# A change to a kernel

A Trainium2 kernel in raw Bass. Each change is traced through the code before it is run; then its result is given, and at the end why.

## The inputs

From the reference program:

~~~python
kernel_name = 'mk_decoder_preln_d1_seqx_r8_8889a7'
~~~

The reference program's inputs, by name, type and shape:

~~~text
x: float32 [8, 256, 256]
ctx_2048: float32 [8, 1601, 256]
L0_attn_Wq: float32 [256, 2048]
L0_attn_Wk: float32 [256, 512]
L0_attn_Wv: float32 [256, 512]
L0_attn_Wo: float32 [2048, 256]
L0_xattn_q_w: float32 [256, 256]
L0_xattn_q_b: float32 [256]
L0_xattn_k_w: float32 [256, 256]
L0_xattn_k_b: float32 [256]
L0_xattn_v_w: float32 [256, 256]
L0_xattn_v_b: float32 [256]
L0_xattn_k_img_w: float32 [256, 256]
L0_xattn_k_img_b: float32 [256]
L0_xattn_v_img_w: float32 [256, 256]
L0_xattn_v_img_b: float32 [256]
L0_xattn_o_w: float32 [256, 256]
L0_xattn_o_b: float32 [256]
L0_xattn_norm_q_w: float32 [256]
L0_xattn_norm_k_w: float32 [256]
L0_xattn_norm_k_img_w: float32 [256]
L0_ffn_Wr: float32 [256, 8]
L0_ffn_Wg: float32 [8, 256, 256]
L0_ffn_Wu: float32 [8, 256, 256]
L0_ffn_Wd: float32 [8, 256, 256]
~~~

## The kernel

This version passes the check below. Parts that the changes do not touch are left out, as marked.

~~~python
import concourse.bass as bass
from concourse import mybir
from contextlib import ExitStack
F32 = mybir.dt.float32
BF16 = mybir.dt.bfloat16
F32R = mybir.dt.float32r
I32 = mybir.dt.int32
ALU = mybir.AluOpType
ACT = mybir.ActivationFunctionType
X_AXIS = mybir.AxisListType.X
P = 128
B, S, D = 8, 256, 256
NT = B * S // P
FT = D // P
LN_EPS, RMS_EPS = 1e-5, 1e-6
HQ, HKV, HD, WIN = 16, 4, 128, 64
NBLK = S // WIN
NSTEP = NBLK * 2
P_RING = 4
NH, XD = 16, 16
N_TXT, N_IMG = 1344, 257
NKEY = N_TXT + N_IMG
KT_TILES = -(-NKEY // P)
LAST = NKEY - (KT_TILES - 1) * P
MIX = N_TXT // P
HALF = N_TXT - MIX * P
NG = 4
XSTEP = NG * KT_TILES
PARTS = [(0, 0), (0, 1), (1, 0), (1, 1), (0, 2), (2, 0), (1, 2)]
KROWS = 16 * len(PARTS)
MAXN = N_TXT // 3
MAX_CHUNKS = [(0, MAXN), (MAXN, MAXN), (2 * MAXN, MAXN), (N_TXT, N_IMG)]
UNITS = 4 * 2 * len(MAX_CHUNKS)
XP_RING = 4
KW_RING = 3
CHUNKS = [(0, 2), (2, 4), (4, 6), (6, 8), (8, 10), (10, 11), (11, 13)]
NCH = len(CHUNKS)
MAX_WINDOWS = [(0, 11), (11, 23), (23, 35), (37, 49)]
K_STEPS = (20, 22, 24, 25, 27, 29, 30)
RMS_OPS = 12
VW = XD + 1
E, F = 8, 256
TG = 4
def kinds_of(t):
    return [(0, 0, P)] if t < MIX else [(0, 0, HALF), (1, HALF, P)] if t == MIX else [(1, 0, key_count(t))]
def chunk_of(t):
    return next((j, t - t0) for j, (t0, t1) in enumerate(CHUNKS) if t0 <= t < t1)
def v_slots(t):
    return (t,) if t < MIX else (MIX, MIX + 1) if t == MIX else (t + 1,)
def key_count(t):
    return LAST if t == KT_TILES - 1 else P
CONTEXT_EVENTS = [e for j, (t0, t1) in enumerate(CHUNKS) for e in [("ct", j)] + [("kv", t) for t in range(t0, t1)]]
EARLY = 9
def early_events():
    return [("xT", 2), ("q", 2)] + [(k, 2, i) for k, i in CONTEXT_EVENTS[:EARLY]]
def squares(e):
    return [("sq", e[1], t) for t in ((KT_TILES, KT_TILES + 1) if e[0] == "q" else (e[2],))]
def with_squares(events):
    return [x for e in events for x in [e] + (squares(e) if e[0] in ("q", "kv") else [])]
def attention_events(tail, prep, early):
    mid = {s: [] for s in range(XSTEP)}
    end = {s: [] for s in range(XSTEP)}
    late = {s: [] for s in range(XSTEP)}
    used = set()
    def use(s, e):
        mid[s] += [e]
        used.add(s)
    def context_event(s, e):
        end[s] += [e]
        if e[0] in ("q", "kv"):
            (mid[s + 1] if s + 1 < XSTEP else end[s]).extend(squares(e))
    def free_step(s):
        while s in used:
            s += 1
        used.add(s)
        return s
# ... lines 77 to 148 left out
def first_events():
    ev = [("ct", 1, 0), ("ct", 1, 1), ("kinds",), ("ln", 1)] + with_squares([("xT", 1), ("q", 1)])
    for j, (t0, t1) in enumerate(CHUNKS):
        ev += with_squares([("kv", 1, t) for t in range(t0, t1)])
        ev += [("ct", 1, j + 2)] if j + 2 < NCH else []
    ev += [("rms", k) for k in range(RMS_OPS)] + [("sc", j) for j in range(NCH + 1)] + [("qt",)]
# ... lines 155 to 166 left out
def last_events():
    return [("pv", -1, XSTEP - 1), ("oev", -1, NG - 1), ("otr", -1, NG - 1), ("atr", -1), ("oproj", -1),
            ("cs", B - 1), ("ca", NT - 2, NT)] + [("cr", NT - 2, NT, k) for k in range(RMS_OPS)] + \
           [("cw", B - 1), ("cT", B - 1)]
MISC = ("cT", "xT", "q", "ct", "kv", "qt", "kt", "mpost", "otr", "atr", "oproj")
TURNS = {
# ... lines 173 to 179 left out
MISC_BANKS = 5
FIRST_MX = next(i for i, e in enumerate(TURNS["first"]) if e[0] == "mx")
def misc_slots(turn):
    k = 0
    for i, e in enumerate(TURNS[turn]):
        if e[0] in MISC:
            yield k % MISC_BANKS if turn == "first" and i < FIRST_MX else 0
            k += 1
        else:
            yield None
MISC_COUNT = {name: sum(m == 0 for m in misc_slots(name)) for name in TURNS}
FIRST_COUNT = [sum(m == i for m in misc_slots("first")) for i in range(MISC_BANKS)]
# ... lines 192 to 210 left out
def decoder_layer(nc, a, out):
    ctx = ExitStack()
    with ctx:
        def sb(name, shape, dt=F32, stack=ctx):
            return stack.enter_context(nc.sbuf_tensor(name, shape, dt))
        def sem(name):
            return ctx.enter_context(nc.semaphore(name))
        X = sb("X", [P, NT, D])
        ident = sb("ident", [P, P])
        identb = sb("identb", [P, P], BF16)
        stats = sb("stats", [P, NT, 6])
# ... lines 222 to 227 left out
        pair = [ctx.enter_context(nc.psum_tensor(f"pair{i}", [P, 2, 512], F32)) for i in range(2)]
        bank = [ctx.enter_context(nc.psum_tensor(f"bank{i}", [P, 512], F32)) for i in range(4)]
# ... lines 230 to 240 left out
        with ExitStack() as sa:
            XT = sb("XT", [P, FT, S], stack=sa)
            XN = sb("XN", [P, 2, D], stack=sa)
            XS = sb("XS", [P, 2, 6], stack=sa)
            XMV = sb("XMV", [P, 2, 2], stack=sa)
            XR = sb("XR", [P, 2], stack=sa)
            wq = sb("wq", [P, FT, HQ * HD], stack=sa)
            wk = sb("wk", [P, FT, HKV * HD], stack=sa)
            wv = sb("wv", [P, FT, HKV * HD], stack=sa)
            wo = sb("wo", [P, HQ, D], stack=sa)
            QT = sb("QT", [P, NBLK, HQ, WIN], stack=sa)
            KT = sb("KT", [P, HKV, S], stack=sa)
            VT = sb("VT", [P, HKV, S], stack=sa)
            V = sb("V", [P, 3, HKV * HD], stack=sa)
            PA = sb("PA", [P, P_RING, 512], stack=sa)
            PT = sb("PT", [P, 2, 512], stack=sa)
            OT = sb("OT", [P, HQ, S], stack=sa)
            maskf = sb("maskf", [P, 3, P], stack=sa)
            mask = sb("mask", [P, 3, 4, P], BF16, stack=sa)
            rowmax = sb("rowmax", [P, P_RING, 4], stack=sa)
# ... lines 261 to 263 left out
        with ExitStack() as sbk:
            kp = sb("kp", [P, 3, FT, NKEY], BF16, stack=sbk)
            kw = sb("kw", [P, KW_RING, FT, 2 * P], stack=sbk)
            qw = sb("qw", [P, FT, S], stack=sbk)
            qp = sb("qp", [P, 3, FT, S], BF16, stack=sbk)
            xn = sb("xn", [P, FT, D], stack=sbk)
            xT = sb("xT", [P, FT, S], stack=sbk)
            qraw = xn
            ctxT = sb("ctxT", [P, 2, FT, 2 * P], stack=sbk)
            Vc = sb("Vc", [P, KT_TILES + 1, NH, VW], stack=sbk)
            KS = sb("KS", [P, NG, 4, NKEY], BF16, stack=sbk)
            QS = sb("QS", [P, NG, 4, S], BF16, stack=sbk)
            PX = sb("PX", [P, XP_RING, 2, 512], stack=sbk)
            kindf = PX[0:2, :, :, :].rearrange("p a b n -> p (a b n)")[:, 0:NKEY]
            kind = PX[0:2, :, :, :].rearrange("p a b n -> p (a b n)")[:, 2048:2048 + (NKEY + 1) // 2].bitcast(BF16)[:, 0:NKEY]
            Osb = sb("Osb", [P, 2, S], stack=sbk)
            attn = sb("attn", [P, 2, D], stack=sbk)
            attnT = sb("attnT", [P, FT, S], stack=sbk)
            junk = sb("junk", [P, D], stack=sbk)
            oproj = sb("oproj", [P, 2, D], stack=sbk)
            sumsq = sb("sumsq", [P, KT_TILES + 2], stack=sbk)
            kq_rstd = sb("kq_rstd", [P, KT_TILES + 2], stack=sbk)
            xmax = sb("xmax", [P, 2, 4, 4], stack=sbk)
            m8 = sb("m8", [P, 2, 2, 4], stack=sbk)
            mneg = sb("mneg", [P, 2, 8], stack=sbk)
            mT = sb("mT", [8, S], BF16, stack=sbk)
            oinv = sb("oinv", [P, 2, 2, 4], stack=sbk)
            otmp = sb("otmp", [P, 2, 2, 64], stack=sbk)
        ahead.close()
        with ExitStack() as sc:
            XN3 = sb("XN3", [P, NT, D], stack=sc)
            XT3 = sb("XT3", [P, 2, FT, B * S], F32R, stack=sc)
            wr = sb("wr", [P, FT, E], stack=sc)
            tri = sb("tri", [P, E, E], stack=sc)
            w3 = sb("w3", [P, 2, 3, FT, F], stack=sc)
            wrp = sb("wrp", [P, 2, FT, P], F32R, stack=sc)
            logitT = sb("logitT", [E, B * S], stack=sc)
            w3p = sb("w3p", [P, 2, 2, 3, FT, F], F32R, stack=sc)
            logit = sb("logit", [P, NT, E], stack=sc)
            prob = sb("prob", [P, NT, E], stack=sc)
            beats = sb("beats", [P, NT, E, E], stack=sc)
            ties = sb("ties", [P, NT, E, E], stack=sc)
            rank = sb("rank", [P, NT, E], stack=sc)
            gate = sb("gate", [P, NT, E], stack=sc)
            top = sb("top", [P, NT], stack=sc)
            topsum = sb("topsum", [P, NT], stack=sc)
            silu = sb("silu", [P, 2, 512], stack=sc)
            hf = sb("hf", [P, 2, 512], stack=sc)
            hT = sb("hT", [P, 2, 2, FT, 512], F32R, stack=sc)
        chain = sem("chain")
        load_x = [sem(f"load_x{i}") for i in range(4)]
        load_const = sem("load_const")
        load_qkv = sem("load_qkv")
        load_o = sem("load_o")
        const_ready = sem("const_ready")
        xn_ready = sem("xn_ready")
        xt_made = sem("xt_made")
        xt_ready = sem("xt_ready")
        a_kv = sem("a_kv")
        a_kv_evac = sem("a_kv_evac")
        a_q = sem("a_q")
        a_q_evac = sem("a_q_evac")
        a_score = sem("a_score")
        a_negmax = sem("a_negmax")
        a_exp = sem("a_exp")
        a_norm = sem("a_norm")
        a_turned = sem("a_turned")
        a_pt = sem("a_pt")
        a_pv = sem("a_pv")
        a_o_evac = sem("a_o_evac")
        load_b = sem("load_b")
        load_kind = sem("load_kind")
        v_init = sem("v_init")
        zero_rows = sem("zero_rows")
        kind_ready = sem("kind_ready")
        kind_rows = sem("kind_rows")
        b_init = sem("b_init")
        ctx_loaded = sem("ctx_loaded")
        gone_ahead = sem("gone_ahead")
        misc_full = [sem(f"misc_full{i}") for i in range(MISC_BANKS)]
        misc_free = [sem(f"misc_free{i}") for i in range(MISC_BANKS)]
        b_xn = sem("b_xn")
        v_copied = sem("v_copied")
        sq_done = sem("sq_done")
        rms_step = sem("rms_step")
        scaled = sem("scaled")
        r1_done = sem("r1_done")
        k2_done = sem("k2_done")
        split_done = sem("split_done")
        kq_loaded = [sem(f"kq_loaded{g}") for g in range(NG)]
        smax_made = sem("smax_made")
        smax_done = sem("smax_done")
        mneg_ready = sem("mneg_ready")
        mT_ready = sem("mT_ready")
        m_rows = sem("m_rows")
        st_made = sem("st_made")
        exp_done = sem("exp_done")
        pv_done = sem("pv_done")
        o_evac = sem("o_evac")
        attn_part = sem("attn_part")
        x_added = sem("x_added")
        load_r = sem("load_r")
# ... lines 366 to 378 left out
        w_lo = sem("w_lo")
        c_h = sem("c_h")
        c_hhi = sem("c_hhi")
        c_hlo = sem("c_hlo")
        c_down = sem("c_down")
        c_down_evac = sem("c_down_evac")
        stored = sem("stored")
        A_KV = 8
        A_KV_EVAC = 10
        def a_kv_read(n):
            return 2 + (0, 1, 2, 3, 4, 6, 8, 9, 10)[n + 1]
        CTX_DMAS = 4
        KQ = 16 * 2 * len(PARTS)
        x_flat = a["x"].rearrange("b s d -> (b s) d")
        out_flat = out.rearrange("b s d -> (b s) d")
        block = ctx.enter_context(nc.Block())
        def misc_banks(pair, bank):
            return [bank[3][:, :]] + [pair[i][:, j, :] for i in range(2) for j in range(2)]
        def dve_link(eng):
            count = [0]
            def link(ins):
                count[0] += 1
                ins.then_inc(chain, 1)
                eng.wait_ge(chain, count[0])
            return link
        def inverse_root(eng, k, src, scale, eps, n, result):
            v, t, y = newton_v[:, 0:n], newton_t[:, 0:n], newton_y[:, 0:n].bitcast(F32)
            if k == 0:
                return eng.tensor_scalar(v, src, scale, eps, ALU.mult, ALU.add)
            if k == 1:
                return eng.tensor_single_scalar(newton_i[:, 0:n], v.bitcast(I32), 1, ALU.logical_shift_right)
            if k == 2:
                return eng.tensor_scalar(newton_y[:, 0:n], newton_i[:, 0:n], -1.0, float(0x5F3759DF), ALU.mult, ALU.add)
            if k % 3 == 0:
                return eng.scalar_tensor_tensor(out=t, in0=y, scalar=-0.5, in1=y, op0=ALU.mult, op1=ALU.mult)
            if k % 3 == 1:
                return eng.tensor_tensor(t, t, v, ALU.mult)
            return eng.scalar_tensor_tensor(out=result if k == RMS_OPS - 1 else y, in0=t, scalar=1.5, in1=y,
                                            op0=ALU.add, op1=ALU.mult)
        def norm_stats(eng):
            link = dve_link(eng)
            for t in range(NT):
                ins = eng.bn_aggr(meanvar[:, t, :], stats[:, t, :])
            link(ins)
            for k in range(RMS_OPS):
                link(inverse_root(eng, k, meanvar[:, :, 1], 1.0, LN_EPS, NT, rstd[:, :]))
            eng.sem_clear(chain)
        @block.sync
        def _(sp):
            for i in range(4):
                sp.dma_start(X[:, 4 * i:4 * i + 4, :],
                             x_flat[512 * i:512 * i + 512, :].rearrange("(t p) d -> p t d", p=P)).then_inc(load_x[i], 16)
            sp.dma_start(ident[:, :], a["c_ident"]).then_inc(load_const, 16)
            sp.dma_start(maskf[:, :, :], a["c_mask"]).then_inc(load_const, 16)
            for w, n in ((wk, "L0_attn_Wk"), (wq, "L0_attn_Wq"), (wv, "L0_attn_Wv")):
                sp.dma_start(w[:, :, :], a[n].rearrange("(f p) n -> p f n", p=P)).then_inc(load_qkv, 16)
            sp.dma_start(wo[:, :, :], a["L0_attn_Wo"].rearrange("(h p) n -> p h n", p=P)).then_inc(load_o, 16)
            def wt(name):
                return a[name].rearrange("(f p) n -> p f n", p=P)
            sp.dma_start(xq_w[:, :, :], wt("wT_q")).then_inc(load_b, 16)
            for i, s in enumerate(("", "_img")):
                sp.dma_start(xkv_w[i][:, :, 0:D], wt(f"wT_k{s}")).then_inc(load_b, 16)
                sp.dma_start(xkv_w[i][:, :, D:2 * D], wt(f"wT_v{s}")).then_inc(load_b, 16)
                sp.dma_start(xkv_b[i][:, 0:D], a[f"L0_xattn_k{s}_b"].partition_broadcast(P)).then_inc(load_b, 16)
                sp.dma_start(xkv_b[i][:, D:2 * D], a[f"L0_xattn_v{s}_b"].partition_broadcast(P)).then_inc(load_b, 16)
            sp.dma_start(xo_w[:, :, :], wt("wT_o")).then_inc(load_b, 16)
            sp.dma_start(xq_b[:, :], a["L0_xattn_q_b"].partition_broadcast(P)).then_inc(load_b, 16)
            sp.dma_start(xo_b[:, :], a["L0_xattn_o_b"].partition_broadcast(P)).then_inc(load_b, 16)
            for i, n in enumerate(("q", "k", "k_img")):
                for f in range(FT):
                    sp.dma_start(norm_w[:, i, f:f + 1],
                                 a[f"L0_xattn_norm_{n}_w"][f * P:(f + 1) * P].unsqueeze(1)).then_inc(load_b, 16)
            c_ = a["ctx_2048"]
            def load_ctx(c):
                cc = c_[bass.ds(c, 1)].rearrange("o k d -> (o k) d")
                sp.dma_start(ctxk[:, 0:MIX, :],
                             cc[N_IMG:N_IMG + MIX * P, :].rearrange("(t p) d -> p t d", p=P)).then_inc(ctx_loaded, 16)
                sp.dma_start(ctxk[0:HALF, MIX, :], cc[N_IMG + MIX * P:NKEY, :]).then_inc(ctx_loaded, 16)
                sp.dma_start(ctxk[HALF:P, MIX, :], cc[0:P - HALF, :]).then_inc(ctx_loaded, 16)
                sp.dma_start(ctxk[:, MIX + 1, :], cc[P - HALF:2 * P - HALF, :]).then_inc(ctx_loaded, 16)
                sp.dma_start(ctxk[0:LAST, MIX + 2, :], cc[2 * P - HALF:N_IMG, :]).then_inc(ctx_loaded, 16)
            def turn(name, b):
                c = b + 1
                events, place = numbered(name, b)
                for e, m, n in events:
                    if e[0] == "ctx":
                        m, n = place[("kt", NCH - 1)]
                        sp.wait_ge(misc_full[m], n + 1)
                        sp.sem_inc(gone_ahead, 1)
                        if name != "near":
                            load_ctx(c + 1)
                    elif e[0] in ("qp", "kq"):
                        g = e[1]
                        sp.wait_ge(split_done, (NCH + 1) * c + 1 if e[0] == "qp" else (NCH + 1) * (c + 1))
                        sp.sem_inc(gone_ahead, 1)
                        if name != "first":
                            sp.wait_ge(st_made, XSTEP * b + KT_TILES * (g + 1))
                            sp.sem_inc(gone_ahead, 1)
                        else:
                            sp.wait_ge(kind_ready, 1)
                        half, r = divmod(g, 2)
                        for i, (pk, pq) in enumerate(PARTS):
                            if e[0] == "kq":
                                sp.dma_start(KS[16 * i:16 * i + 16, g, :, :],
                                             kp[64 * r:64 * r + 64, pk, half, :]).then_inc(kq_loaded[g], 16)
                            if g or e[0] == "qp":
                                sp.dma_start(QS[16 * i:16 * i + 16, g, :, :],
                                             qp[64 * r:64 * r + 64, pq, half, :]).then_inc(kq_loaded[g], 16)
                    elif e[0] == "mpost":
                        g = e[1]
                        sp.wait_ge(mT_ready, NG * b + g + 1)
                        sp.sem_inc(gone_ahead, 1)
                        sp.dma_start(QS[KROWS:KROWS + 2, g % NG, :, :], mT[:, :]).then_inc(m_rows, 16)
            load_ctx(0)
            sp.wait_ge(a_kv_evac, 2 + A_KV_EVAC * B)
            sp.dma_start(kindf, a["c_kind"]).then_inc(load_kind, 16)
            sp.wait_ge(kind_ready, 1)
            sp.wait_ge(zero_rows, 1)
            for g in range(NG):
                for h in range(4):
                    sp.dma_start(KS[KROWS:KROWS + 2, g, h, :], kind).then_inc(kind_rows, 16)
            turn("first", -1)
            turn("head", 0)
            with sp.Fori(1, B - 2) as b:
                turn("body", b)
            turn("near", B - 2)
            for g in range(NG):
                sp.wait_ge(kq_loaded[g], KQ * B)
            sp.wait_ge(split_done, (NCH + 1) * B)
            sp.dma_start(wr[:, :, :], a["L0_ffn_Wr"].rearrange("(f p) n -> p f n", p=P)).then_inc(load_r, 16)
            sp.dma_start(tri[:, :, :], a["c_tri"]).then_inc(load_r, 16)
            def load_expert(e, i):
                for j, n in enumerate(("L0_ffn_Wg", "L0_ffn_Wu", "L0_ffn_Wd")):
                    sp.dma_start(w3[:, i, j, :, :],
                                 a[n][bass.ds(e, 1)].rearrange("o (f p) n -> p (o f) n", p=P)).then_inc(load_w[i], 16)
            load_expert(0, 0)
            load_expert(1, 1)
            turn("foot", B - 1)
            with sp.Fori(1, E // 2) as k:
                for i in range(2):
                    sp.wait_ge(w_lo, 2 * k + i - 1)
                    sp.sem_inc(gone_ahead, 1)
                    load_expert(2 * k + i, i)
            for g in range(TG):
                sp.wait_ge(c_down_evac, 2 + 2 * (TG * (E - 1) + g + 1))
                sp.dma_start(out_flat[512 * g:512 * g + 512, :].rearrange("(t p) d -> p t d", p=P),
                             X[:, 4 * g:4 * g + 4, :]).then_inc(stored, 16)
            sp.wait_ge(stored, 16 * TG)
        @block.tensor
        def _(pe):
            def turn_x(b):
                pe.wait_ge(xn_ready, b + 1)
                for f in range(FT):
                    for u in range(2):
                        mm = pe.transpose(pair[0][:, 0, f * S + u * P:f * S + (u + 1) * P], XN[:, u, f * P:(f + 1) * P],
                                          ident[:, :])
                mm.then_inc(xt_made, 1)
            pe.wait_ge(load_const, 32)
            turn_x(0)
            pe.wait_ge(load_qkv, 48)
            pe.wait_ge(const_ready, 1)
            def batch(b, last):
                pe.wait_ge(xt_ready, b + 1)
                def project(dst, w, head):
                    for f in range(FT):
                        mm = pe.matmul(dst, w[:, f, head * HD:(head + 1) * HD], XT[:, f, :],
                                       start=(f == 0), stop=(f == FT - 1))
                    return mm
                def kv_bank(n):
                    if n >= 2:
                        pe.wait_ge(a_kv_evac, A_KV_EVAC * b + a_kv_read(n - 2))
                    else:
                        pe.wait_ge(a_kv_evac, A_KV_EVAC * b + n + 1)
                    return bank[2 + n % 2]
                def kv_heads(k):
                    w = wk if k < 2 else wv
                    dst = kv_bank(k)
                    for u in range(2):
                        mm = project(dst[:, u * S:(u + 1) * S], w, 2 * (k % 2) + u)
                    mm.then_inc(a_kv, 1)
                def q_heads(k):
                    pe.wait_ge(a_q_evac, 8 * b + k + 1)
                    for u in range(2):
                        mm = project(bank[k % 2][:, u * S:(u + 1) * S], wq, 2 * k + u)
                    mm.then_inc(a_q, 1)
                def v_turn(t):
                    dst = kv_bank(4 + t)
                    pe.wait_ge(a_kv_evac, A_KV_EVAC * b + a_kv_read(3))
                    for g in range(HKV):
                        mm = pe.transpose(dst[:, g * P:(g + 1) * P], VT[:, g, t * P:(t + 1) * P], ident[:, :])
                    mm.then_inc(a_kv, 1)
                def output(t, heads):
                    if heads[0] == 0:
                        kv_bank(6 + t)
                        pe.wait_ge(a_o_evac, 2 + NSTEP * b + NSTEP // 2 * (t + 1))
                    for h in heads:
                        mm = pe.matmul(bank[2 + t][:, 0:D], OT[:, h, t * P:(t + 1) * P], wo[:, h, :],
                                       start=(h == 0), stop=(h == HQ - 1))
                    if heads[-1] == HQ - 1:
                        mm.then_inc(a_kv, 1)
                def scores(i):
                    blk, j = divmod(i, 2)
                    if i < 2:
                        pe.wait_ge(a_kv_evac, A_KV_EVAC * b + a_kv_read(1))
                        pe.wait_ge(a_q_evac, 2 + 8 * b + 4 * (j + 1))
                    pe.wait_ge(a_exp, NSTEP * b + i + 1)
                    sbank = pair[0][:, i % 2, :]
                    pe.matmul(sbank, identb[:, :], mask[:, (0, 1, 2, 1)[blk], :, :], start=True, stop=False,
                              skip_group_check=True)
                    if blk == 2:
                        spans = [(0, 128, 64), (64, 64, 64)]
                    else:
                        spans = [(0, 128 if blk == 3 else 0, 128)]
                    for gg in range(2):
                        g = 2 * j + gg
                        for p2 in range(2):
                            h = 4 * g + 2 * p2
                            for c, k0, n in spans:
                                o = (2 * gg + p2) * P + c
                                mm = pe.matmul(sbank[:, o:o + n], QT[:, blk, h:h + 2, :].rearrange("p h q -> p (h q)"),
                                               KT[:, g, k0:k0 + n], start=False, stop=True, skip_group_check=True)
                    mm.then_inc(a_score, 1)
                def turn_probs(i):
                    pe.wait_ge(a_norm, NSTEP * b + i + 1)
                    pe.wait_ge(a_pt, NSTEP * b + i + 1)
                    for q in range(4):
                        mm = pe.transpose(pair[1][:, i % 2, q * P:(q + 1) * P], PA[:, i % P_RING, q * P:(q + 1) * P],
                                          ident[:, :])
                    mm.then_inc(a_turned, 1)
                def values(i):
                    blk, j = divmod(i, 2)
                    if i == 0:
                        pe.wait_ge(a_kv_evac, A_KV_EVAC * b + a_kv_read(5))
                    pe.wait_ge(a_pt, 2 + NSTEP * b + i + 1)
                    pe.wait_ge(a_o_evac, NSTEP * b + i + 1)
                    for gg in range(2):
                        g = 2 * j + gg
                        mm = pe.matmul(bank[i % 2][:, gg * 256:(gg + 1) * 256], V[:, (0, 0, 2, 1)[blk], g * HD:(g + 1) * HD],
                                       PT[:, i % 2, gg * 256:(gg + 1) * 256], start=True, stop=True)
                    mm.then_inc(a_pv, 1)
                for k in range(4):
                    kv_heads(k)
                    q_heads(k)
                q_heads(4)
                v_turn(0)
                scores(0)
                q_heads(5)
                v_turn(1)
                for k in range(6, 8):
                    q_heads(k)
                pe.wait_ge(load_o, 16)
                for i in range(1, NSTEP + 3):
                    if i < NSTEP:
                        scores(i)
                    if 2 <= i < NSTEP + 2:
                        turn_probs(i - 2)
                    if i == NSTEP:
# ... lines 636 to 647 left out
            ST, SM, OB = pair, (bank[0], bank[1]), bank[2]
# ... lines 649 to 652 left out
            def turn(name, b):
                c = b + 1
                events, place = numbered(name, b)
                for e, m, n in events:
                    kind_, arg = e[0], e[1:]
                    MB = misc[m]
# ... lines 659 to 698 left out
                    elif kind_ == "otr":
                        bb, g = b + arg[0], arg[1]
                        pe.wait_ge(o_evac, 1 + NG * bb + g + 1)
                        for kd in range(2):
                            for qt in range(2):
                                o = (2 * kd + qt) * P
                                mm = pe.transpose(MB[:, o:o + P], Osb[:, kd, qt * P:(qt + 1) * P], ident[:, :])
                        mm.then_inc(misc_full[m], 1)
                    elif kind_ == "atr":
                        pe.wait_ge(attn_part, NG * b)
                        for f in range(FT):
                            for qt in range(2):
                                o = f * S + qt * P
                                mm = pe.transpose(MB[:, o:o + P], attn[:, qt, f * P:(f + 1) * P], ident[:, :])
                        mm.then_inc(misc_full[m], 1)
                    elif kind_ == "oproj":
# ... lines 715 to 719 left out
                    elif kind_ == "mpost":
                        pe.wait_ge(mneg_ready, NG * b + arg[0] + 1)
                        for qt in range(2):
                            mm = pe.transpose(MB[0:8, qt * P:(qt + 1) * P], mneg[:, qt, :], ident[:, :])
                        mm.then_inc(misc_full[m], 1)
                    elif kind_ == "cT":
                        p = arg[0]
                        pe.wait_ge(xn_ready, NT // 2 + p + 1)
                        for f in range(FT):
                            for u in range(2):
                                o = f * S + u * P
                                mm = pe.transpose(MB[:, o:o + P], XN3[:, 2 * p + u, f * P:(f + 1) * P], ident[:, :])
                        mm.then_inc(misc_full[m], 1)
                    elif kind_ == "xT":
                        pe.wait_ge(b_xn, b + arg[0] + 1)
                        for f in range(FT):
                            for u in range(2):
                                o = f * S + u * P
                                mm = pe.transpose(MB[:, o:o + P], xn[:, u, f * P:(f + 1) * P], ident[:, :])
                        mm.then_inc(misc_full[m], 1)
                    elif kind_ == "q":
# ... lines 741 to 748 left out
                    elif kind_ == "ct":
# ... lines 750 to 752 left out
                        for f in range(FT):
                            for i, t in enumerate(range(*CHUNKS[j])):
                                kn = key_count(t)
                                o = f * 2 * P + i * P
                                mm = pe.transpose(MB[:, o:o + kn], ctxk[0:kn, t, f * P:(f + 1) * P],
                                                  ident[0:kn, 0:kn])
                        mm.then_inc(misc_full[m], 1)
                    elif kind_ == "kv":
# ... lines 761 to 770 left out
                    elif kind_ == "qt":
                        pe.wait_ge(scaled, (NCH + 1) * c + 1)
                        for f in range(FT):
                            for u in range(2):
                                o = f * S + u * P
                                mm = pe.transpose(MB[:, o:o + P], qraw[:, u, f * P:(f + 1) * P], ident[:, :])
                        mm.then_inc(misc_full[m], 1)
                    elif kind_ == "kt":
                        j = arg[0]
                        pe.wait_ge(scaled, (NCH + 1) * c + j + 2)
                        t0, t1 = CHUNKS[j]
                        for f in range(FT):
                            for t in range(t0, t1):
                                kn = key_count(t)
                                o = f * 256 + (t - t0) * P
                                mm = pe.transpose(MB[:, o:o + kn], ctxk[0:kn, t, f * P:(f + 1) * P], ident[0:kn, 0:kn])
                        mm.then_inc(misc_full[m], 1)
            turn("first", -1)
# ... lines 789 to 798 left out
            def product(dst, stationary, moving, first, last):
                for k, (s_, m_) in enumerate(((0, 0), (0, 1), (1, 0))):
                    mm = pe.matmul(dst, stationary(s_), moving(m_), start=first and k == 0, stop=last and k == 2)
                return mm
# ... lines 803 to 809 left out
            for t in range(NT):
                if t % (NT // 2) == 0:
                    pe.wait_ge(c_router_evac, 2 * t // NT + 1)
                mm = pe.transpose(bank[2][:, t * E:(t + 1) * E], logitT[:, t * P:(t + 1) * P], ident[0:E, 0:E])
            mm.then_inc(c_logit, 1)
            def gate_up(i, e, g):
                n = TG * e + g
                for m in range(FT):
                    pe.wait_ge(c_h, 2 * n + m + 1)
                    for j in range(2):
                        for f in range(FT):
                            mm = product(pair[m][:, j, :], lambda p: w3p[:, i, p, j, f, m * P:(m + 1) * P],
                                         lambda p: XT3[:, p, f, 512 * g:512 * (g + 1)], f == 0, f == FT - 1)
                    mm.then_inc(c_gu, 1)
            def down(i, e, g):
                n = TG * e + g
                pe.wait_ge(c_hlo, 2 + 2 * n + 2)
                for u in range(2):
                    pe.wait_ge(c_down_evac, 2 * n + u + 1)
                    for t in range(2):
                        for m in range(FT):
                            o = (2 * u + t) * P
                            mm = product(bank[u][:, t * D:(t + 1) * D], lambda p: hT[:, g % 2, p, m, o:o + P],
                                         lambda p: w3p[:, i, p, 2, m, :], m == 0, m == FT - 1)
                    mm.then_inc(c_down, 1)
# ... lines 835 to 844 left out
        def _(act):
# ... lines 846 to 848 left out
            def move_x(b):
                act.wait_ge(xt_made, b + 1)
                act.activation(XT[:, :, :], pair[0][:, 0, :].rearrange("p (f n) -> p f n", f=FT), ACT.Copy).then_inc(xt_ready, 1)
            move_x(0)
            def batch(b, last):
                def move_q(k):
                    act.wait_ge(a_q, 8 * b + k + 1)
                    act.activation(QT[:, :, 2 * k:2 * k + 2, :].rearrange("p b h q -> p h b q"),
                                   bank[k % 2][:, :].rearrange("p (h b q) -> p h b q", h=2, b=NBLK),
                                   ACT.Copy).then_inc(a_q_evac, 1)
                for k in range(5):
                    move_q(k)
                for i in range(NSTEP + 2):
                    if i < NSTEP:
                        act.wait_ge(a_negmax, NSTEP * b + i + 1)
                        act.wait_ge(a_turned, NSTEP * b + i + 1)
                        for q in range(4):
                            ins = act.activation(PA[:, i % P_RING, q * P:(q + 1) * P], pair[0][:, i % 2, q * P:(q + 1) * P],
                                                 ACT.Exp, bias=negmax[:, i % P_RING, q:q + 1], scale=1.0 / HD,
                                                 accum_out=rowsum[:, i % P_RING, q:q + 1])
                        ins.then_inc(a_exp, 1)
                    if i == 0:
                        for k in range(5, 8):
                            move_q(k)
                    if i >= 2:
                        k = i - 2
                        act.wait_ge(a_turned, P_RING + NSTEP * b + k + 1)
                        act.wait_ge(a_pv, NSTEP * b + k + 1)
                        act.activation(PT[:, k % 2, :], pair[1][:, k % 2, :], ACT.Copy).then_inc(a_pt, 1)
                if not last:
                    move_x(b + 1)
# ... lines 880 to 882 left out
            ST, OB = pair, bank[2]
# ... lines 884 to 986 left out
            act.wait_ge(wr_zeros, 1)
            act.activation(wrp[:, 0, :, 0:E], wr[:, :, :], ACT.Copy).then_inc(wr_split, 1)
            def split(e, i):
                act.wait_ge(load_w[i], 24 * (e - i) + 48)
                act.activation(w3p[:, i, 0, :, :, :], w3[:, i, :, :, :], ACT.Copy).then_inc(w_hi, 1)
            split(0, 0)
            for i in range(2):
                act.wait_ge(c_router, i + 1)
                act.activation(logitT[:, 1024 * i:1024 * (i + 1)], pair[i][0:E, :, :].rearrange("p a n -> p (a n)"),
                               ACT.Copy).then_inc(c_router_evac, 1)
            act.wait_ge(c_shift, 1)
            act.activation(prob[:, :, :], logit[:, :, :], ACT.Exp).then_inc(c_exp, 1)
            def experts(e2, last):
                for i in range(2):
                    e = e2 + i
                    for g in range(TG):
                        n = TG * e + g
                        for m in range(FT):
                            act.wait_ge(c_gu, 2 * n + m + 1)
                            act.wait_ge(c_h, 2 * n + m + 1)
                            act.activation(silu[:, m, :], pair[m][:, 0, :], ACT.Silu).then_inc(c_silu, 1)
                            if g == 0 and m == 0 and not (last and i):
                                split(e + 1, 1 - i)
                            act.wait_ge(c_h, 2 + 2 * n + m + 1)
                            act.activation(hT[:, g % 2, 0, m, :], hf[:, m, :], ACT.Copy).then_inc(c_hhi, 1)
            with act.Fori(0, E - 2, 2) as e2:
                experts(e2, False)
            experts(E - 2, True)
        @block.vector
        def _(dve):
            dve.sem_inc(a_kv_evac, 2)
            dve.sem_inc(a_o_evac, 2)
            def norm_x(b, link):
                for u in range(2):
                    xv = X[:, bass.ds(2 * b + u, 1), :].rearrange("p o d -> p (o d)")
                    ins = dve.bn_stats(XS[:, u, :], xv)
                link(ins)
                for u in range(2):
                    ins = dve.bn_aggr(XMV[:, u, :], XS[:, u, :])
                link(ins)
                for k in range(RMS_OPS):
                    link(inverse_root(dve, k, XMV[:, :, 1], 1.0, LN_EPS, 2, XR[:, :]))
                for u in range(2):
                    xv = X[:, bass.ds(2 * b + u, 1), :].rearrange("p o d -> p (o d)")
                    ins = dve.tensor_scalar(XN[:, u, :], xv, XMV[:, u, 0:1], XR[:, u:u + 1], ALU.subtract, ALU.mult)
                ins.then_inc(xn_ready, 1)
            dve.wait_ge(load_x[0], 16)
            norm_x(0, dve_link(dve))
            dve.sem_clear(chain)
            dve.wait_ge(load_const, 32)
            dve.tensor_copy(identb[:, :], ident[:, :])
            for m in range(4):
                ins = dve.tensor_copy(mask[:, :, m, :], maskf[:, :, :])
            ins.then_inc(const_ready, 1)
            for i in range(1, 4):
                dve.wait_ge(load_x[i], 16)
            def batch(b, last):
                link = dve_link(dve)
                for k in range(4):
                    dve.wait_ge(a_kv, A_KV * b + k + 1)
                    dve.tensor_copy((KT if k < 2 else VT)[:, 2 * (k % 2):2 * (k % 2) + 2, :],
                                    bank[2 + k % 2][:, :].rearrange("p (h n) -> p h n", h=2)).then_inc(a_kv_evac, 1)
                def move_v(t):
                    dve.wait_ge(a_kv, A_KV * b + 5 + t)
                    dve.tensor_copy(V[:, t, :], bank[2 + t][:, :]).then_inc(a_kv_evac, 1)
                    lo, hi = (64, 128) if t == 0 else (0, 64)
                    dve.tensor_copy(V[lo:hi, 2, :], bank[2 + t][lo:hi, :]).then_inc(a_kv_evac, 1)
                def add_output(t):
                    dve.wait_ge(a_kv, A_KV * b + 7 + t)
                    xv = X[:, bass.ds(2 * b + t, 1), :].rearrange("p o d -> p (o d)")
                    dve.tensor_tensor(xv, xv, bank[2 + t][:, 0:D], ALU.add).then_inc(a_kv_evac, 1)
                    dve.wait_ge(a_kv_evac, A_KV_EVAC * b + a_kv_read(6 + t))
                    link(dve.bn_stats(stats[:, bass.ds(2 * b + t, 1), :].rearrange("p o s -> p (o s)"), xv))
                move_v(0)
                for i in range(NSTEP + 3):
                    if i < NSTEP:
                        r = i % P_RING
                        dve.wait_ge(a_score, NSTEP * b + i + 1)
                        link(dve.tensor_reduce(rowmax[:, r, :], pair[0][:, i % 2, :].rearrange("p (q k) -> p q k", q=4),
                                               X_AXIS, ALU.max))
                        dve.tensor_scalar(negmax[:, r, :], rowmax[:, r, :], -1.0 / HD, None, ALU.mult).then_inc(a_negmax, 1)
                    if i == 0:
                        move_v(1)
                        if not last:
                            norm_x(b + 1, link)
                    if 1 <= i < NSTEP + 1:
                        r = (i - 1) % P_RING
                        dve.wait_ge(a_exp, 2 + NSTEP * b + i)
                        link(dve.reciprocal(rowinv[:, r, :], rowsum[:, r, :]))
                        pv = PA[:, r, :].rearrange("p (q k) -> p q k", q=4)
                        dve.tensor_tensor(pv, pv, rowinv[:, r, :].unsqueeze(2).to_broadcast([P, 4, P]), ALU.mult)\
                           .then_inc(a_norm, 1)
                    if i >= 3:
                        k = i - 3
                        blk, j = divmod(k, 2)
                        dve.wait_ge(a_pv, 2 + NSTEP * b + k + 1)
                        dve.tensor_copy(OT[:, 8 * j:8 * j + 8, blk * WIN:(blk + 1) * WIN],
                                        bank[k % 2][:, :].rearrange("p (h n) -> p h n", h=8)).then_inc(a_o_evac, 1)
                for t in range(2):
                    add_output(t)
                dve.sem_clear(chain)
            with dve.Fori(0, B - 1) as b:
                batch(b, False)
            batch(B - 1, True)
            SM, OB = (bank[0], bank[1]), bank[2]
            misc = misc_banks(pair, bank)
            dve.sem_inc(smax_done, 2)
            dve.wait_ge(a_kv_evac, 2 + A_KV_EVAC * B)
            dve.memset(sumsq[:, :], 1.0).then_inc(b_init, 1)
            dve.memset(OB[:, :], 0.0).then_inc(b_init, 1)
            dve.wait_ge(b_init, 2)
            norm_stats(dve)
            dve.wait_ge(load_b, 16 * 18)
            def turn(name, b):
                c = b + 1
                events, place = numbered(name, b)
                link = dve_link(dve)
                for e, m, n in events:
                    kind_, arg = e[0], e[1:]
                    MB, MB2 = misc[m], misc[m].rearrange("p (u n) -> p u n", u=2)
                    if kind_ == "mx":
                        g, u = arg
                        h, r = divmod(u, 8)
                        qt, ch = divmod(r, 4)
                        dve.wait_ge(smax_made, UNITS * (NG * b + g) + u + 1)
                        dve.tensor_reduce(xmax[:, qt, h, ch:ch + 1], SM[u % 2][:, 0:MAX_CHUNKS[ch][1]], X_AXIS, ALU.max)\
                           .then_inc(smax_done, 1)
                    elif kind_ == "mred":
                        g = arg[0]
                        dve.wait_ge(smax_done, 2 + UNITS * (NG * b + g + 1))
                        dve.tensor_reduce(m8[:, :, 0, :], xmax[:, :, :, 0:3], X_AXIS, ALU.max)
                        link(dve.tensor_copy(m8[:, :, 1, :], xmax[:, :, :, 3]))
                        dve.tensor_scalar(mneg[:, :, :], m8[:, :, :, :].rearrange("p a k h -> p a (k h)"), -1.0, None,
                                          ALU.mult).then_inc(mneg_ready, 1)
# ... lines 1121 to 1155 left out
                    elif kind_ == "cr":
                        t0, t1, k = arg
                        link(inverse_root(dve, k, meanvar[:, t0:t1, 1], 1.0, LN_EPS, t1 - t0, rstd[:, t0:t1]))
                    elif kind_ == "cw":
                        if arg[0] == 0:
# ... lines 1161 to 1230 left out
            def hidden(e, g):
                n = TG * e + g
                for m in range(FT):
                    dve.wait_ge(c_silu, 2 * n + m + 1)
                    dve.wait_ge(c_hlo, 2 * n + m + 1)
                    dve.tensor_tensor(hf[:, m, :], silu[:, m, :], pair[m][:, 1, :], ALU.mult).then_inc(c_h, 1)
            def add(e, g):
                n = TG * e + g
                for u in range(2):
                    dve.wait_ge(c_down, 2 * n + u + 1)
                    for t in range(2):
                        tile = 4 * g + 2 * u + t
                        ins = dve.scalar_tensor_tensor(out=X[:, tile, :], in0=bank[u][:, t * D:(t + 1) * D],
                                                       scalar=gate[:, tile, bass.ds(e, 1)], in1=X[:, tile, :],
                                                       op0=ALU.mult, op1=ALU.add)
                    ins.then_inc(c_down_evac, 1)
# ... lines 1247 to 1263 left out
            def expert(e, last):
                for g in range(TG):
                    if g + 1 < TG:
                        hidden(e, g + 1)
                    elif not last:
                        hidden(e + 1, 0)
                    add(e, g)
# ... lines 1271 to 1318 left out
            def split(e, i):
                pool.wait_ge(w_hi, e + 1)
                pool.tensor_tensor(w3p[:, i, 1, :, :, :], w3[:, i, :, :, :], w3p[:, i, 0, :, :, :].bitcast(F32),
                                   ALU.subtract).then_inc(w_lo, 1)
            def experts(e2, last):
                for i in range(2):
                    e = e2 + i
                    for g in range(TG):
                        n = TG * e + g
                        for m in range(FT):
                            pool.wait_ge(c_hhi, 2 * n + m + 1)
                            pool.tensor_tensor(hT[:, g % 2, 1, m, :], hf[:, m, :], hT[:, g % 2, 0, m, :].bitcast(F32),
                                               ALU.subtract).then_inc(c_hlo, 1)
                        if g == 1 and not (last and i):
                            split(e + 1, 1 - i)
# ... lines 1334 to 1343 left out
def kernel(**inputs):
# ... lines 1345 to 1347 left out
    def constants():
        r = _np.arange(P)[:, None] % WIN
        k = _np.arange(P)[None, :]
        own = (k < WIN) & (k <= r)
        std = (k >= r + 1) & (k <= r + WIN)
        swap = ((k < WIN) & (k <= r)) | ((k >= WIN) & (k - WIN >= r + 1))
        mask = _np.stack([_np.where(m, 0.0, -1e30) for m in (own, std, swap)], 1).astype(_np.float32)
        tri = _np.broadcast_to(_np.tril(_np.ones((E, E), _np.float32), -1), (P, E, E))
        kinds = _np.zeros((2, NKEY), _np.float32)
        kinds[0, :N_TXT] = 1.0
        kinds[1, N_TXT:] = 1.0
        return {"c_ident": _np.eye(P, dtype=_np.float32), "c_mask": mask, "c_tri": _np.ascontiguousarray(tri), "c_kind": kinds}
    data = {n: _np.asarray(v) for n, v in inputs.items()}
    for n in ("q_w", "q_b", "k_w", "k_b", "k_img_w", "k_img_b", "norm_q_w", "norm_k_w", "norm_k_img_w"):
# ... lines 1362 to 1368 left out
    for name, v in data.items():
        v = _np.ascontiguousarray(v)
        arrays[f"in_{name}"] = v
        aps[name] = nc.dram_tensor(f"in_{name}", v.shape, mybir.dt.from_np(v.dtype), kind="ExternalInput").ap()
    out = nc.dram_tensor("out_x", (B, S, D), F32, kind="ExternalOutput").ap()
# ... lines 1374 to 1377 left out
~~~

## The check

Each version is built for the chip and then run in the instruction-level simulator with its race detector on. The run must end, and the outputs must be finite and agree with the reference within bounds. A version can fail by a data race, a semaphore race, a deadlock, NaN or inf, wrong values, a read of memory that it has not written, or a refusal by the build. The simulator fills memory that was never written with NaN and refuses most reads of bytes that still belong to an earlier tile.

## Change 1, to the kernel above

~~~diff
--- before.py
+++ after.py
@@ -12,6 +12,7 @@
 B, S, D = 8, 256, 256
 NT = B * S // P
 FT = D // P
+X_LOADS = [(0, 2), (2, 6), (6, 11), (11, 16)]
 LN_EPS, RMS_EPS = 1e-5, 1e-6
 HQ, HKV, HD, WIN = 16, 4, 128, 64
 NBLK = S // WIN
@@ -311,9 +312,11 @@
             hf = sb("hf", [P, 2, 512], stack=sc)
             hT = sb("hT", [P, 2, 2, FT, 512], F32R, stack=sc)
         chain = sem("chain")
-        load_x = [sem(f"load_x{i}") for i in range(4)]
+        load_x = [sem(f"load_x{i}") for i in range(len(X_LOADS))]
         load_const = sem("load_const")
-        load_qkv = sem("load_qkv")
+        load_k = sem("load_k")
+        load_q = [sem(f"load_q{q}") for q in range(4)]
+        load_v = sem("load_v")
         load_o = sem("load_o")
         const_ready = sem("const_ready")
         xn_ready = sem("xn_ready")
@@ -425,14 +428,24 @@
             eng.sem_clear(chain)
         @block.sync
         def _(sp):
-            for i in range(4):
-                sp.dma_start(X[:, 4 * i:4 * i + 4, :],
-                             x_flat[512 * i:512 * i + 512, :].rearrange("(t p) d -> p t d", p=P)).then_inc(load_x[i], 16)
+            def load_tiles(i):
+                t0, t1 = X_LOADS[i]
+                sp.dma_start(X[:, t0:t1, :], x_flat[P * t0:P * t1, :].rearrange("(t p) d -> p t d", p=P)).then_inc(load_x[i], 16)
+            def load_heads(w, n, h0, h1, done):
+                sp.dma_start(w[:, :, h0 * HD:h1 * HD],
+                             a[n][:, h0 * HD:h1 * HD].rearrange("(f p) n -> p f n", p=P)).then_inc(done, 16)
+            load_tiles(0)
             sp.dma_start(ident[:, :], a["c_ident"]).then_inc(load_const, 16)
+            load_heads(wk, "L0_attn_Wk", 0, HKV, load_k)
+            load_heads(wq, "L0_attn_Wq", 0, 4, load_q[0])
+            load_heads(wv, "L0_attn_Wv", 0, HKV, load_v)
             sp.dma_start(maskf[:, :, :], a["c_mask"]).then_inc(load_const, 16)
-            for w, n in ((wk, "L0_attn_Wk"), (wq, "L0_attn_Wq"), (wv, "L0_attn_Wv")):
-                sp.dma_start(w[:, :, :], a[n].rearrange("(f p) n -> p f n", p=P)).then_inc(load_qkv, 16)
+            for q in range(1, 4):
+                load_heads(wq, "L0_attn_Wq", 4 * q, 4 * q + 4, load_q[q])
+            load_tiles(1)
             sp.dma_start(wo[:, :, :], a["L0_attn_Wo"].rearrange("(h p) n -> p h n", p=P)).then_inc(load_o, 16)
+            for i in range(2, len(X_LOADS)):
+                load_tiles(i)
             def wt(name):
                 return a[name].rearrange("(f p) n -> p f n", p=P)
             sp.dma_start(xq_w[:, :, :], wt("wT_q")).then_inc(load_b, 16)
@@ -533,10 +546,8 @@
                         mm = pe.transpose(pair[0][:, 0, f * S + u * P:f * S + (u + 1) * P], XN[:, u, f * P:(f + 1) * P],
                                           ident[:, :])
                 mm.then_inc(xt_made, 1)
-            pe.wait_ge(load_const, 32)
+            pe.wait_ge(load_const, 16)
             turn_x(0)
-            pe.wait_ge(load_qkv, 48)
-            pe.wait_ge(const_ready, 1)
             def batch(b, last):
                 pe.wait_ge(xt_ready, b + 1)
                 def project(dst, w, head):
@@ -552,11 +563,13 @@
                     return bank[2 + n % 2]
                 def kv_heads(k):
                     w = wk if k < 2 else wv
+                    pe.wait_ge(load_k if k < 2 else load_v, 16)
                     dst = kv_bank(k)
                     for u in range(2):
                         mm = project(dst[:, u * S:(u + 1) * S], w, 2 * (k % 2) + u)
                     mm.then_inc(a_kv, 1)
                 def q_heads(k):
+                    pe.wait_ge(load_q[k // 2], 16)
                     pe.wait_ge(a_q_evac, 8 * b + k + 1)
                     for u in range(2):
                         mm = project(bank[k % 2][:, u * S:(u + 1) * S], wq, 2 * k + u)
@@ -583,6 +596,8 @@
                         pe.wait_ge(a_q_evac, 2 + 8 * b + 4 * (j + 1))
                     pe.wait_ge(a_exp, NSTEP * b + i + 1)
                     sbank = pair[0][:, i % 2, :]
+                    if i == 0:
+                        pe.wait_ge(const_ready, 1)
                     pe.matmul(sbank, identb[:, :], mask[:, (0, 1, 2, 1)[blk], :, :], start=True, stop=False,
                               skip_group_check=True)
                     if blk == 2:
@@ -1038,8 +1053,6 @@
             for m in range(4):
                 ins = dve.tensor_copy(mask[:, :, m, :], maskf[:, :, :])
             ins.then_inc(const_ready, 1)
-            for i in range(1, 4):
-                dve.wait_ge(load_x[i], 16)
             def batch(b, last):
                 link = dve_link(dve)
                 for k in range(4):
@@ -1068,6 +1081,8 @@
                     if i == 0:
                         move_v(1)
                         if not last:
+                            for q in range(1, len(X_LOADS)):
+                                dve.wait_ge(load_x[q], 16)
                             norm_x(b + 1, link)
                     if 1 <= i < NSTEP + 1:
                         r = (i - 1) % P_RING
~~~

### Trace

1. The hunks in the diff's order.
 - Constants: `X_LOADS = [(0, 2), (2, 6), (6, 11), (11, 16)]` is new.
 - Semaphores: `load_x` is sized by `len(X_LOADS)` (still 4). `load_qkv` is replaced by `load_k`, `load_q[0..3]` and `load_v`.
 - Sync queue: X is cut along `X_LOADS`, wq is cut into four groups of heads, and the order becomes X tiles 0-1, ident, wk, wq group 0, wv, maskf, wq groups 1-3, X 2-5, wo, X 6-10, X 11-15.
 - Tensor prologue: `load_const` is waited to 16 instead of 32, and the waits on `load_qkv` and `const_ready` go.
 - `kv_heads` gains a wait on `load_k` or `load_v`; `q_heads` gains one on `load_q[k // 2]`.
 - `scores` gains `const_ready` at i == 0.
 - Vector: the waits on `load_x[1..3]` move from before `batch` to just before `norm_x(b + 1, link)`.

2. Do the new X pieces cover X? Tiles 0-1, 2-5, 6-10 and 11-15 make 16 = NT. For i = 2 the source is rows 768 to 1408, 640 rows, rearranged to [128, 5, 256], against `X[:, 6:11, :]`. The shapes agree and the pieces do not overlap.

3. Who reads X before the moved waits? `norm_x(0, ...)` reads tiles 0 and 1, after `dve.wait_ge(load_x[0], 16)`, which now covers exactly those two. In batch 0, `norm_x(1)` reads tiles 2 and 3 behind waits on `load_x[1]`, `[2]` and `[3]`. `add_output` in batch 0 writes tiles 0 and 1, already landed. A middle trip, b = 3, reads tiles 8 and 9; the waits are met by then, since nothing printed clears or decreases these semaphores. Batch 7 skips the block, but batches 0 to 6 waited. Each `load_x[q]` has one DMA of 16, so 16 means all of it landed. This place closes.

4. Can the moved X waits hang? The sync queue issues all X loads before its first printed wait, `sp.wait_ge(a_kv_evac, 2 + A_KV_EVAC * B)`. Nothing the vector engine does is needed for them, so no cycle arises.

5. The weights. `kv_heads(0)` and `(1)` read wk after `load_k` reaches 16; one DMA of heads 0-3 covers all 512 columns. `kv_heads(2)` and `(3)` read wv after `load_v`. `q_heads(k)` reads heads 2k and 2k+1. k = 0: heads 0, 1, group 0. k = 3: heads 6, 7, group 1, columns 512 to 1023. k = 7: heads 14, 15, group 3. Each group is `4 * q` to `4 * q + 4` with its own semaphore, so k // 2 names the right one. The source slice [256, 512] becomes [128, 2, 512], equal to the destination slice. Each of these six semaphores carries one increment of 16 and is waited to the full amount.

6. `const_ready` moved. It is incremented after `identb` and `mask` are written, in that order on one vector queue. In the printed code the first tensor reads of `identb` and `mask` are in `scores(0)`, and the new wait stands directly before that matmul. The projections read XT and the weights; `v_turn` reads `ident`, not `identb`. Later scores follow in queue order. Does the removed wait leave a bank unguarded? `pair[0]` is written by `turn_x(0)` and next by `scores(0)`, and `batch` first waits on `xt_ready`, which follows ACT's read of `pair[0]`. Banks 0 to 3 keep their evacuation waits. This closes too.

7. The prologue wait. Who increments `load_const`? There are two DMAs:
 `sp.dma_start(ident[:, :], a["c_ident"]).then_inc(load_const, 16)` and
 `sp.dma_start(maskf[:, :, :], a["c_mask"]).then_inc(load_const, 16)`.
 The total is 32. The vector engine waits for 32 before it reads either, which is unambiguous. The tensor engine now waits for 16 and then runs `turn_x(0)`, whose transposes read `ident[:, :]`.

8. Does 16 mean that ident has landed? The maskf DMA is issued with no wait between it and the ident DMA; only the wk, wq group 0 and wv loads stand between, and the sync engine waits on none of them. Both can be in flight together. The Trainium skill's page on DMA says completion is not FIFO per issuing engine, and that two in-flight DMAs sharing one semaphore can meet a threshold meant for the first with increments of the second. With, say, 12 of ident's engine increments landed and 4 of maskf's, the value is 16 while some of ident is not yet written. Placement on the queue gives no order of completion.

9. Is there another order that saves it? The tensor engine also waits on `xn_ready`, 1, from the vector engine's `norm_x(0)`. Before that increment the vector engine has waited only on `load_x[0]`, which belongs to another DMA; its `load_const` wait of 32 comes after `norm_x(0)`. So neither `xn_ready` nor anything else before `turn_x(0)` implies ident. The old value 32 required both DMAs, and either order of arrival was harmless. The new value names one of two unordered increments.

10. What would follow? The wait at 16 can be met by different increments, and behind it the read of `ident` is unordered with its DMA write. Both come from one place. The ambiguous wait is the root, and it is decided at the semaphore before the transpose's read. Under the printed queue order ident would usually land first, so the values would likely be right in a given run, but the race detector judges the order.

11. Other uses of the shared count. `load_b`, `load_w[i]` and `stored` are waited to the total of what has been issued, so they have no such partial threshold. Semaphore names grow by five, and the printed list stays under the 256 on the core, of which some are reserved. Users of `load_qkv` or `load_x` in left-out lines cannot be judged; the printed ones are all converted.

12. Weighing. X pieces, weights, `const_ready` and queue progress hold. The one fault is `pe.wait_ge(load_const, 16)` with two unordered DMAs of 16 on that semaphore, present on every schedule and met at the first tensor instructions. The forecast is a semaphore race report, with a data race on `ident` as the less likely label for the same fault.

Verdict before the run: it fails with a semaphore race (chance of passing: 7 in 100).

### Result

The version failed with a semaphore race.

~~~text
SemaphoreRace: PE (I-597) waits for semaphore $105 load_const >= 16, which can be met by SP (I-53) (incremented it to 16) and also by SP (I-57) (incremented it to 32): on hardware the wait may pass after either.
~~~

## Trying a fix

Steps 7 to 9 of the trace already found this fault: I-53 fits the `ident` load and I-57 the `maskf` load, both on `load_const`. The repair gives `maskf` its own semaphore, so the tensor engine's wait for 16 counts only `ident`.

~~~diff
--- before.py
+++ after.py
@@ -315,4 +315,5 @@
         load_x = [sem(f"load_x{i}") for i in range(len(X_LOADS))]
         load_const = sem("load_const")
+        load_mask = sem("load_mask")
         load_k = sem("load_k")
         load_q = [sem(f"load_q{q}") for q in range(4)]
@@ -440,5 +441,5 @@
             load_heads(wq, "L0_attn_Wq", 0, 4, load_q[0])
             load_heads(wv, "L0_attn_Wv", 0, HKV, load_v)
-            sp.dma_start(maskf[:, :, :], a["c_mask"]).then_inc(load_const, 16)
+            sp.dma_start(maskf[:, :, :], a["c_mask"]).then_inc(load_mask, 16)
             for q in range(1, 4):
                 load_heads(wq, "L0_attn_Wq", 4 * q, 4 * q + 4, load_q[q])
@@ -1049,5 +1050,6 @@
             norm_x(0, dve_link(dve))
             dve.sem_clear(chain)
-            dve.wait_ge(load_const, 32)
+            dve.wait_ge(load_const, 16)
+            dve.wait_ge(load_mask, 16)
             dve.tensor_copy(identb[:, :], ident[:, :])
             for m in range(4):
~~~

`load_const` now receives one increment of 16, so the tensor engine's wait proves that `ident` landed. The vector engine waits for both loads before it copies them, and `const_ready` carries that order to `scores(0)`. One semaphore is added. The risks are a left-out wait for `load_const` at 32, which would now hang, and a second fault hidden behind this early stop; the other moved waits were traced as sound, so a pass is expected. Chance of passing: 90 in 100.

The patched version passed the check.

The pass confirms that the fault is gone in the simulator; the patched version was not run on a chip. The patch cures it: each of `load_const` and `load_mask` has one printed increment of 16, and each wait for one of them asks for 16. Nothing of the change is given up, and the load order stays as the change set it. The left-out wait for `load_const` at 32 that the forecast named as a risk did not show: the run ended.

## Why change 1 failed

The rule is that a wait for part of a semaphore's count names no DMA when more than one can supply that part and nothing orders their increments. An increment that the wait did not count is safe when it is ordered after the wait, or after the increments that the wait counted; the `maskf` increment was ordered after neither. The race detector's message applies it, and the Trainium skill's DMA page supports it. The kernel before the change had the same shared semaphore but waited for 32, the sum of both, before `turn_x(0)`.

A chip could transpose with a partly written `ident`; harm by that page, though not run and possibly rare.

The trace in hindsight. The forecast was right, and steps 7 to 9 decided it. Step 9 has one slip, "the vector engine has waited only on `load_x[0]`": `norm_x` also waits on `chain` through `link`, which the vector engine increments itself, so the conclusion holds.

The patched version keeps the new X pieces, the per-group weight waits and the moved `const_ready`, so the pass agrees with steps 2 to 6 in the simulator. Step 11 left unprinted users of the converted semaphores open; the pass shows none that fails the check. Step 8's partly landed `ident` is not run.

To carry over. When a wait is lowered from the total to a part of a semaphore's count, list every increment that the wait is not meant to count. Where the increments are those of DMAs, each must be ordered after the wait or after the increments that the wait counts. If one is ordered after neither, the wait may pass on it, and the issue order of the DMAs does not say which has landed.
